# A change to a kernel

A Trainium2 kernel in raw Bass. Each change is traced through the code before it is run; then its result is given, and at the end why.

## The inputs

From the reference program:

~~~python
kernel_name = 'mk_conv_attn_hybrid_d2_conv_nchw256_r4_ddac19'
~~~

The reference program's inputs, by name, type and shape:

~~~text
x: float32 [4, 64, 56, 56]
L0_conv_w1c: float32 [32, 64]
L0_conv_b1c: float32 [32]
L0_conv_w2c: float32 [32, 64]
L0_conv_b2c: float32 [32]
L0_conv_w3c: float32 [64, 64]
L0_conv_b3c: float32 [64]
L0_conv_bn1_g: float32 [32]
L0_conv_bn1_b: float32 [32]
L0_conv_bn1_m: float32 [32]
L0_conv_bn1_v: float32 [32]
L0_conv_cw1: float32 [32, 32]
L0_conv_bn2_g: float32 [32]
L0_conv_bn2_b: float32 [32]
L0_conv_bn2_m: float32 [32]
L0_conv_bn2_v: float32 [32]
L0_conv_cw2: float32 [8, 32]
L0_conv_cw2_b: float32 [8]
L1_attn_att_w: float32 [192]
L1_attn_z_w: float32 [64, 128]
L1_attn_z_b: float32 [64]
L1_attn_r_w: float32 [64, 128]
L1_attn_r_b: float32 [64]
L1_attn_f_w: float32 [64, 128]
L1_attn_f_b: float32 [64]
L1_ffn_Wg: float32 [64, 8]
L1_ffn_bg: float32 [8]
L1_ffn_W1: float32 [8, 64, 256]
L1_ffn_b1: float32 [8, 256]
L1_ffn_W2: float32 [8, 256, 64]
L1_ffn_b2: float32 [8, 64]
~~~

## The kernel

This version passes the check below. Parts that the changes do not touch are left out, as marked.

~~~python
from contextlib import ExitStack
import numpy as np
import concourse.bass as bass
from concourse import mybir
F32 = mybir.dt.float32
F16 = mybir.dt.float16
ALU = mybir.AluOpType
ACT = mybir.ActivationFunctionType
AX = mybir.AxisListType
B, C, H, W = 4, 64, 56, 56
PIX = H * W
PAIRS = B // 2
# ... lines 13 to 15 left out
NH, SP = 8, 8
NQ = 4
ROWS = 8
CH = ROWS * W
NCH = H // ROWS
# ... lines 21 to 30 left out
    at, out = 0, {}
# ... lines 32 to 44 left out
        def sb(name, shape, dt=F32):
            return ctx.enter_context(nc.sbuf_tensor(name, shape, dt))
        def sem(name):
            return ctx.enter_context(nc.semaphore(name))
# ... lines 49 to 57 left out
        half = sb("cp_half", [128, 2])
# ... lines 59 to 77 left out
        def vec(name):
            a = CONV_COLS["vec"][0] + VEC[name]
            return cst[:, a:a + 1]
        def mat(name, i=0, n=128):
            a = CONV_COLS[name][0] + i * n
            return cst[:, a:a + n]
# ... lines 84 to 106 left out
                def link(ins):
                    n[0] += 1
                    ins.then_inc(dve, 1)
                    v.wait_ge(dve, n[0])
# ... lines 111 to 200 left out
def conv_main(nc, x, cst, front, win, x3_dram, x3_sent, conv_out, tres_in, last_in, early_added):
    with ExitStack() as ctx:
        def sb(name, shape, dt=F32):
            return ctx.enter_context(nc.sbuf_tensor(name, shape, dt))
        def psum(name, shape):
            return ctx.enter_context(nc.psum_tensor(name, shape, F32))
        def sem(name):
            return ctx.enter_context(nc.semaphore(name))
# ... lines 209 to 215 left out
        top = sb("cm_top", [128, 2, CH])
# ... lines 217 to 233 left out
        top_done = sem("cm_top_done")
# ... lines 235 to 250 left out
        LAST = STEPS - 1
# ... lines 252 to 254 left out
        def mat(name, n=128):
            a = CONV_COLS[name][0]
            return cst[:, a:a + n]
        def vec(name):
            a = CONV_COLS["vec"][0] + VEC[name]
            return cst[:, a:a + 1]
# ... lines 261 to 268 left out
        with nc.Block() as block:
# ... lines 270 to 387 left out
            def _(act):
# ... lines 389 to 392 left out
                def hidden(s):
# ... lines 394 to 397 left out
                    act.activation(hid[0:n, s % 2, :, :], ps_hid[0:n, :, 0:CH], ACT.Relu,
                                   bias=vec("t2")[0:n]).then_inc(hrelu_done, 1)
                def logits(s):
                    act.wait_ge(logit_done, s + 1)
                    act.activation(lg[:, s % RING, :], ps_lg[:, 0:CH], ACT.Identity,
                                   bias=lane_bias(s)).then_inc(logit_out, 1)
# ... lines 404 to 414 left out
                def sums_out(c):
# ... lines 416 to 419 left out
                    act.copy(cout[:, :, :], ps_acc[:, :, 0:CH]).then_inc(acc_out, 1)
                def place(c):
# ... lines 422 to 426 left out
                    for q in range(NQ):
                        part = slice(32 * q, 32 * q + 32)
                        ins = act.copy(rden_d[part, q, :], rden_q[part, :, :].rearrange("p h n -> p (h n)"))
                    ins.then_inc(rden_placed, 1)
                def widened(c):
# ... lines 432 to 434 left out
                    act.copy(rden[:, :], ps_lg[:, 0:CH]).then_inc(wide_out, 1)
# ... lines 436 to 455 left out
            def _(pe):
                def hidden(s):
# ... lines 458 to 461 left out
                    for q in range(n):
                        for b in range(B):
                            rows = slice(32 * b, 32 * b + 32)
                            ins = pe.matmul(ps_hid[32 * q:32 * q + 32, b, 0:CH], mat("cw1")[rows, 32 * b:32 * b + 32],
                                            diff[rows, s % ND, q, :], start=True, stop=True,
                                            tile_position=(32 * b, 32 * q))
                    ins.then_inc(hid_done, 1)
                def logits(s):
# ... lines 470 to 473 left out
                    if k < 2 and c >= 1:
                        pe.wait_ge(top_done, 2 * (c - 1) + k + 1)
# ... lines 476 to 481 left out
                def rotate(c, turn):
                    pe.wait_ge(run_done, min(N, (c + 1) * STEPS + turn))
                    if turn == 1:
                        pe.wait_ge(top_done, 2 * c + 1)
# ... lines 486 to 493 left out
                def sums(s, hs):
# ... lines 495 to 500 left out
                    for r in range(4):
                        ins = pe.matmul(ps_acc[32 * r:32 * r + 32, hs, 0:CH + EXT], mat("tap_in", 32),
                                        prod[:, hs, r, :], start=(k == 0), stop=(k == STEPS - 1),
                                        tile_position=(0, 32 * r))
# ... lines 505 to 521 left out
TT = 128
NT = -(-PIX // TT)
LAST = PIX - (NT - 1) * TT
GROUP = 4
NG = -(-NT // GROUP)
E, HID = 8, 256
HT = E * HID // 128
EP = E // 2
# ... lines 530 to 535 left out
TVEC = {n: i for i, n in enumerate(["keep", "one", "wa", "wb", "wc", "bz", "br", "bf"])}
# ... lines 537 to 540 left out
def columns_of(k):
    return slice(k * CH, (k + 1) * CH) if isinstance(k, int) else bass.ds(k * CH, CH)
def tile_tokens(n):
    return TT if n < NT - 1 else LAST
def group_tiles(g):
    return range(GROUP * g, min(NT, GROUP * (g + 1)))
def attention(nc, tok, tres, xa, xhat, xT, xs, vh, vl, wa, attn, early_added, last_in, t1_dram, in_t, rden_dram):
    with ExitStack() as ctx:
        def sb(name, shape, dt=F32):
            return ctx.enter_context(nc.sbuf_tensor(name, shape, dt))
        def psum(name, shape):
            return ctx.enter_context(nc.psum_tensor(name, shape, F32))
# ... lines 553 to 573 stand in the diff
        den = sb("at_den", [DP, DN])
        var = sb("at_var", [128, PAIRS, 2 * NT])
        rstd = sb("at_rstd", [128, PAIRS, 2 * NT])
        mhalf = sb("at_mhalf", [128, 2 * NT])
        flat = attn[:, :, :].rearrange("p b n -> p (b n)")
        sq = flat[:, 0:NT * 128].rearrange("p (n c) -> p n c", c=128)
        hi = [attn[:, B - PAIRS + t, :].bitcast(F16)[:, 0:PIX] for t in range(PAIRS)]
        lo = [attn[:, B - PAIRS + t, :].bitcast(F16)[:, PIX:2 * PIX] for t in range(PAIRS)]
        stage = flat[:, 0:2 * CH].rearrange("p (a n) -> p a n", a=2)
        moved_half = flat[:, 2 * CH:4 * CH].rearrange("p (a n) -> p a n", a=2)
        ps_s = psum("at_ps_s", [128, 2, 2, BANK])
        ps_m = psum("at_ps_m", [128, RB, BANK])
        ps_a = psum("at_ps_a", [128, BANK])
        SL = (NT + 1) // 2
# ... lines 588 to 595 stand in the diff
        turned_out = sem("at_turned_out")
        squared = sem("at_squared")
        var_done = sem("at_var_done")
# ... lines 599 to 603 left out
        hi_done = sem("at_hi_done")
# ... lines 605 to 607 left out
        spread = [sem(f"at_spread{b}") for b in range(B)]
        v_done = sem("at_v_done")
        vh_done = sem("at_vh_done")
        vl_done = sem("at_vl_done")
        rough_done = sem("at_rough_done")
        rough_max = sem("at_rough_max")
        top_done = sem("at_top_done")
        top_turned = sem("at_top_turned")
        top_half = sem("at_top_half")
        top_in = sem("at_top_in")
# ... lines 618 to 630 left out
        def mat(name, i=0, n=128):
            a = TOK_COLS[name][0] + i * n
            return tok[:, a:a + n]
        def vec(name):
# ... lines 635 to 661 stand in the diff
            return ps_m[:, g % 2, :] if t == 0 else ps_s[:, 0, g % 2, :]
        def back_bank(t, g):
            if t == 0:
                return ps_a if g % 2 else ps_m[:, RB - 1, :]
            return ps_s[:, 1, g % 2, :]
        def sum_rows(m):
            return slice(64, 128) if m % 2 == 0 else slice(0, 64)
        def group_rows(g):
            return tile_tokens(group_tiles(g)[-1])
        def group_columns(g):
            tiles = group_tiles(g)
            return slice(tiles[0] * TT, tiles[0] * TT + sum(tile_tokens(n) for n in tiles))
        def first_bank(k):
            return ps_s[:, k % 4 // 2, k % 2, 0:CH]
        with nc.Block() as block:
            @block.sync
            def _(sp):
                for t in range(PAIRS):
                    sp.wait_ge(early_added, t + 1)
                    sp.wait_ge(added, t + 1)
# ... lines 682 to 700 stand in the diff
                        sp.dma_start(halves[:, a, :],
                                     stage[64 * a + C - 1:64 * a + C, n % 2, :]
                                     .rearrange("p (a n) -> p a n", n=DN)).then_inc(gathered, 16)
# ... lines 704 to 710 left out
                    sp.dma_start(rden[:, :], rden_dram.broadcast_to([128, CH])).then_inc(rden_in, 16)
                stack(0)
                for i in range(B * NCH):
                    if i >= 2:
                        denominators(*divmod(i - 2, NCH), i - 2)
                    maxima(*divmod(i, NCH))
                    if i == 0:
                        stack(1)
                    if i == (B - 1) * NCH:
                        sp.wait_ge(score_done, 2 * NCH * SL)
# ... lines 721 to 731 stand in the diff
                        w = group_rows(g)
                        rows = slice(2 * GROUP * g, min(2 * NT, 2 * GROUP * (g + 1)))
                        pool.wait_ge(var_done, t * NG + g + 1)
                        pool.tensor_tensor(rstd[0:w, t, rows], var[0:w, t, rows], mhalf[0:w, rows],
                                           ALU.pow).then_inc(rstd_done, 1)
                def finish(m, k, n, par):
                    at = attn[sum_rows(m), 2 * (m // 2) + 1, columns_of(k)]
                    pool.wait_ge(divided, n + 2)
                    pool.wait_ge(half_in, (n + 1) * 16)
                    pool.tensor_tensor(at, stage[sum_rows(m), par, :], moved_half[sum_rows(m), par, :],
# ... lines 742 to 744 left out
                    pool.tensor_tensor(at, at, rden[sum_rows(m), :], ALU.mult).then_inc(divided, 1)
# ... lines 746 to 750 left out
            def _(pe):
                def turn(t, g):
# ... lines 753 to 762 left out
                    ins.then_inc(turned, 1)
                def turn_back(t, g):
# ... lines 765 to 767 left out
                    elif g >= 2:
                        pe.wait_ge(back_out, t * NG + g - 1)
                    for n in group_tiles(g):
                        w = tile_tokens(n)
                        ins = pe.transpose(back_bank(t, g)[:, (n % GROUP) * TT:(n % GROUP) * TT + w],
# ... lines 773 to 809 stand in the diff
                        if s == 0 and isinstance(n, int) and n == 0:
                            pe.wait_ge(prob_zero, 1)
                        elif s == 0:
                            pe.wait_ge(sums_out, n)
                        pe.wait_ge(exp_done, n * SL + s + 1)
# ... lines 815 to 870 stand in the diff
                            if s < NG:
# ... lines 872 to 889 stand in the diff
            @block.scalar
            def _(act):
                def query_half(b, k, u, bank):
# ... lines 893 to 899 stand in the diff
                    for s in range(SL):
                        if step != (0, 0):
                            n = i - 1
                            act.wait_ge(score_done, n * SL + s + 1)
                            if s == SL - 1 and step != (0, 1):
                                act.wait_ge(sum_done, n * SL)
                            elif NP <= s < SL - 1:
                                act.wait_ge(sum_done, n * SL + s - NP + 1)
                            elif s < NP and step != (0, 1):
                                act.wait_ge(sum_done, n * SL + s - NP)
# ... lines 910 to 922 left out
                def turn_out(t, g):
                    tiles = group_tiles(g)
                    w = group_rows(g)
                    here = slice(tiles[0], tiles[-1] + 1)
                    act.wait_ge(turned, t * NG + g + 1)
                    act.copy(xT[0:w, t, here, :].rearrange("p n c -> p (n c)"),
                             turn_bank(t, g)[0:w, 0:128 * len(tiles)])
                    if t > 0:
                        act.wait_ge(var_done, g + 1)
                    act.activation(sq[0:w, here, :].rearrange("p n c -> p (n c)"),
                                   turn_bank(t, g)[0:w, 0:128 * len(tiles)], ACT.Square).then_inc(turned_out, 1)
                def turn_back_out(t, g):
                    at = group_columns(g)
                    bank = back_bank(t, g)[:, 0:at.stop - at.start]
# ... lines 937 to 948 stand in the diff
                    if g >= 2:
                        turn_back_out(0, g - 2)
                act.wait_ge(ready, 1)
                for k in range(NCH):
                    query_half(0, k, k, first_bank(k))
                steps(act, body)
            @block.vector
            def _(v):
                n = [0]
                def link(ins):
                    n[0] += 1
                    ins.then_inc(chain, 1)
                    v.wait_ge(chain, n[0])
                def query_rest(b, k, u, bank):
                    v.wait_ge(vh_done, u + 1)
                    v.scalar_tensor_tensor(out=vl[:, b, columns_of(k)], in0=bank, scalar=vbias[:, :],
                                           in1=vh[:, b, columns_of(k)], op0=ALU.add,
                                           op1=ALU.subtract).then_inc(vl_done, 1)
                def rows(g):
                    return slice(2 * GROUP * g, min(2 * NT, 2 * GROUP * (g + 1)))
                def by_row(tile, g):
                    tiles = group_tiles(g)
# ... lines 971 to 975 left out
                def variance(t, g):
                    w = group_rows(g)
                    v.wait_ge(turned_out, t * NG + g + 1)
                    link(v.tensor_reduce(var[0:w, t, rows(g)], by_row(sq, g), AX.X, ALU.add))
                    v.tensor_scalar(var[0:w, t, rows(g)], var[0:w, t, rows(g)], 1.0 / C, EPS, ALU.mult,
                                    ALU.add).then_inc(var_done, 1)
                def normalize(t, g):
                    at = by_row(xT[:, t, :, :], g)
                    v.wait_ge(rstd_done, t * NG + g + 1)
                    v.tensor_tensor(at, at, rstd[0:group_rows(g), t, rows(g)].unsqueeze(2).broadcast_to(list(at.shape)),
                                    ALU.mult).then_inc(normed, 1)
                def lower(g):
                    at = group_columns(g)
                    v.wait_ge(hi_done, g + 1)
                    v.scalar_tensor_tensor(out=lo[0][:, at], in0=back_bank(0, g)[:, 0:at.stop - at.start],
                                           scalar=vec("keep"), in1=hi[0][:, at], op0=ALU.mult,
                                           op1=ALU.subtract).then_inc(split, 1)
                def second_half(t):
# ... lines 994 to 1005 stand in the diff
                        v.memset(xT[:, t, 0:NT - 1, c], 1.0)
                        ins = v.memset(xT[0:LAST, t, NT - 1:NT, c], 1.0)
                    return ins
# ... lines 1009 to 1022 stand in the diff
                for t in range(PAIRS):
                    add(t)
                for g in range(NG + 3):
                    if g < NG:
                        variance(0, g)
                    if 1 <= g <= NG:
# ... lines 1029 to 1036 stand in the diff
                def block_out(n, par):
                    v.wait_ge(sum_done, n * SL + SL)
                    v.wait_ge(divided, n + 1)
                    v.tensor_copy(stage[:, par, :], ps_a[:, 0:CH]).then_inc(sums_out, 1)
                def invert(n):
                    v.wait_ge(gathered, (n + 1) * 32)
# ... lines 1043 to 1083 stand in the diff
def gates_and_experts(nc, tok, ffn_c, wa, xhat, xT, attn, tres, in_t, t1_dram, out):
    with ExitStack() as ctx:
        def sb(name, shape, dt=F32):
            return ctx.enter_context(nc.sbuf_tensor(name, shape, dt))
        def sem(name):
            return ctx.enter_context(nc.semaphore(name))
        R = NT * 2
# ... lines 1091 to 1113 left out
        part = sb("ge_part", [128, EP, CH])
# ... lines 1115 to 1121 left out
        hi = [own16[t][:, 2, :] for t in range(PAIRS)]
        lo = [own16[t][:, 3, :] for t in range(PAIRS)]
# ... lines 1124 to 1158 left out
        turned = sem("ge_turned")
# ... lines 1160 to 1165 left out
        hi_done = sem("ge_hi_done")
# ... lines 1167 to 1186 left out
        def mat(name, i=0, n=128):
            cols, tile = (FFN_COLS, ffn) if name in FFN_COLS else (TOK_COLS, tok)
            a = cols[name][0] + i * n
            return tile[:, a:a + n]
        def vec(name):
            a = TOK_COLS["tvec"][0] + TVEC[name]
            return tok[:, a:a + 1]
# ... lines 1194 to 1200 left out
        def tokens_of(g):
            tiles = group_tiles(g)
# ... lines 1203 to 1214 left out
        with nc.Block() as block:
            @block.sync
            def _(sp):
                sp.dma_start(ffn[:, :], ffn_c).then_inc(ffn_in, 16)
                sp.dma_start(tres[:, 1, :], t1_dram[1]).then_inc(in_t[1], 16)
                def stack(t, p):
                    sp.wait_ge(split, t * NG + (4 if p == 0 else NG))
                    at = cut(p)
                    for i in range(2):
                        part_i = slice(64 * i, 64 * i + 64)
                        sp.dma_start(own16[t][0:64, i, at], hi[t][part_i, at]).then_inc(stacked[t][p], 16)
# ... lines 1226 to 1228 left out
                def body(b, k, u, before):
                    if (b, k) == (1, NCH - 2):
                        for p in range(2):
                            stack(1, p)
                    sp.wait_ge(res_done, u + 1)
                    i = b % 2
                    sp.dma_start(bass.AP(tensor=out.tensor, offset=b * C * PIX + k * CH, ap=[[PIX, C], [1, CH]]),
                                 tres[64 * i:64 * i + 64, b // 2, columns_of(k)]).then_inc(sent, 16)
# ... lines 1237 to 1481 left out
                def body(b, k, u, before):
                    for j in range(HT):
                        n = order(j // HP2)[j % HP2][0]
                        act.wait_ge(h_done, u * HT + j + 1)
                        if before or j >= NHB:
                            act.wait_ge(o_done, u * EP + j // HP2 - 1)
                        act.activation(hid[:, j % NHB, :], hidden_bank(j)[:, 0:CH], ACT.Gelu,
                                       bias=mat("b1", n, 1)).then_inc(gelu_done, 1)
                        if mixed(b, k):
                            aside(u, j)
# ... lines 1492 to 1494 left out
            def _(v):
                n_dve = [0]
                def link(ins):
                    n_dve[0] += 1
                    ins.then_inc(dve, 1)
                    v.wait_ge(dve, n_dve[0])
# ... lines 1501 to 1514 left out
                def variance(t, g):
                    w = group_rows(g)
                    v.wait_ge(turned_out, t * NG + g + 1)
                    link(v.tensor_reduce(var[0:w, rows_of(g)],
                                         squares(t, g).rearrange("p n (i c) -> p (n i) c", i=2), AX.X, ALU.add))
                    v.tensor_scalar(var[0:w, rows_of(g)], var[0:w, rows_of(g)], 1.0 / C, EPS, ALU.mult,
                                    ALU.add).then_inc(var_done, 1)
                def normalize(t, g):
                    at = by_row(xT[:, t, :, :], g)
                    v.wait_ge(rstd_done, t * NG + g + 1)
                    v.tensor_tensor(at, at, rstd[0:group_rows(g), rows_of(g)].unsqueeze(2).broadcast_to(list(at.shape)),
                                    ALU.mult).then_inc(normed, 1)
# ... lines 1527 to 1531 left out
                def biased(t):
                    v.wait_ge(logits_done, (t + 1) * NG)
                    for a, w in ((0, NT - 1), (NT - 1, NT)):
                        p = TT if a == 0 else LAST
                        bg = mat("bg", 0, 2 * E)[0:p].unsqueeze(1).broadcast_to([p, w - a, 2 * E])
                        ins = v.tensor_tensor(lg[0:p, 2 * a:2 * w, :].rearrange("p (n i) e -> p n (i e)", i=2),
# ... lines 1538 to 1628 left out
                def body(b, k, u, before):
                    for ep in range(EP):
                        v.wait_ge(wide_done, u * EP + ep + 1)
                        if before or ep >= 1:
                            v.wait_ge(part_done, u * EP + ep)
                        v.tensor_copy(wide[:, :], ps_w[:, 0:CH]).then_inc(wide_out, 1)
                        v.wait_ge(o_done, u * EP + ep + 1)
                        v.wait_ge(wide_out, u * EP + ep + 1)
                        if ep == 1 and before:
                            residual(*before, u - 1)
                        if before:
                            v.wait_ge(sum_done, u * 3)
                        v.scalar_tensor_tensor(out=part[:, ep, :], in0=out_bank(b, k, ep)[:, 0:CH], scalar=mat("b2", ep, 1),
                                               in1=wide[:, :], op0=ALU.add,
                                               op1=ALU.mult).then_inc(part_done, 1)
                        if mixed(b, k):
                            aside(u, ep)
# ... lines 1646 to 1681 left out
                def body(b, k, u, before):
                    for n in range(3):
                        pool.wait_ge(part_done, u * EP + n + 2)
                        if n == 2 and before:
                            pool.wait_ge(total_done, u)
                        if n > 0:
                            pool.wait_ge(sum_done, u * 3 + n)
                        out = total[:, n // 2, :]
                        pool.tensor_tensor(out, part[:, 0, :] if n == 0 else total[:, 0, :], part[:, n + 1, :],
                                           ALU.add).then_inc(sum_done, 1)
                        if mixed(b, k):
                            aside(u, n)
# ... lines 1694 to 1700 left out
        at = cols[name][0] + i * a.shape[1]
# ... lines 1702 to 1704 left out
    drop = np.eye(C, dtype=f)
    drop[C - 1, :] = -1.0
    drop[C - 1, C - 1] = 0.0
    put("drop", np.tile(drop, (2, 2)))
# ... lines 1709 to 1736 left out
    v[:, TVEC["keep"]] = np.tile(np.arange(C) < C - 1, 2)
    v[:, TVEC["one"]] = np.tile(np.arange(C) == C - 1, 2)
    a = w["L1_attn_att_w"]
    v[:, TVEC["wa"]] = np.tile(a[:C], 2)
    v[:C, TVEC["wb"]] = a[C:2 * C]
    v[:, TVEC["wc"]] = np.tile(a[2 * C:], 2)
# ... lines 1743 to 1752 left out
        def sb(name, shape):
            return whole.enter_context(nc.sbuf_tensor(name, shape, F32))
# ... lines 1755 to 1759 left out
        wa = sb("wa", [128, 3 * C])
# ... lines 1761 to 1773 left out
        xhat = second_window(win)
        with nc.sbuf_tensor("attn", [128, B, PIX], F32) as attn:
            with nc.sbuf_tensor("vh", [128, B, PIX], F16) as vh, nc.sbuf_tensor("vl", [128, B, PIX], F16) as vl:
# ... lines 1777 to 1784 left out
        at = CONV_COLS[name][0] + i * a.shape[1]
# ... lines 1786 to 1816 left out
    rows = {n: np.tile(w["L0_conv_" + s], B) for n, s in
            (("b1", "b1c"), ("b2", "b2c"), ("g1", "bn1_g"), ("t1", "bn1_b"), ("m1", "bn1_m"), ("v1", "bn1_v"),
             ("g2", "bn2_g"), ("t2", "bn2_b"), ("m2", "bn2_m"), ("v2", "bn2_v"))}
    for s, n in enumerate(("b3a", "b3b")):
        rows[n] = np.broadcast_to(b3[:, s].T, (B, 4, NH)).reshape(128)
# ... lines 1822 to 1841 left out
~~~

## The check

Each version is built for the chip and then run in the instruction-level simulator with its race detector on. The run must end, and the outputs must be finite and agree with the reference within bounds. A version can fail by a data race, a semaphore race, a deadlock, NaN or inf, wrong values, a read of memory that it has not written, or a refusal by the build. The simulator fills memory that was never written with NaN and refuses most reads of bytes that still belong to an earlier tile.

## Change 1, to the kernel above

~~~diff
--- before.py
+++ after.py
@@ -553,21 +553,24 @@
         def sem(name):
             return ctx.enter_context(nc.semaphore(name))
         QT = 4
-        MAXIMA = NT * NCH
-        LAST_ROUGH = 9
-        BLOCK_AT, INVERT_AT = 2, 4
+        HALF_KEYS = (NT - 1) // 2 * TT
+        KEYS = HALF_KEYS // 4
+        PARTS = 8
+        MAXIMA = NT * PARTS
+        SPREAD = 16 * 9
+        BLOCK_AT, INVERT_AT = 5, 13
         RB, TURN_BANK, PROJECT_BANK = 3, 1, 2
         BACK_AFTER = 3
-        TURN_AT, PROJECT_AT = 10, 11
+        PROJECT_AT = 11
         DP, DN = 16, CH // 16
         NP = 3
         prob = sb("at_prob", [128, NP, 2, CH])
         prob_last = sb("at_prob_last", [128, CH])
-        mpart = sb("at_mpart", [TT, QT, NCH])
+        mpart = sb("at_mpart", [TT, NT, PARTS])
         mtop = sb("at_mtop", [TT, QT])
         mrow = sb("at_mrow", [QT, TT], F16)
-        proj = sb("at_proj", [128, 128])
-        proj16 = sb("at_proj16", [128, 2, 2, C], F16)
+        proj = sb("at_proj", [128, C])
+        ones_row = sb("at_ones_row", [2, HALF_KEYS], F16)
         vbias = sb("at_vbias", [128, 1])
         rden = sb("at_rden", [128, CH])
         halves = sb("at_halves", [DP, 2, DN])
@@ -588,8 +591,7 @@
         LAG = 2
         folded = sem("at_folded")
         proj_set = sem("at_proj_set")
-        proj_folded = sem("at_proj_folded")
-        proj_split = sem("at_proj_split")
+        ones_set = sem("at_ones_set")
         added = sem("at_added")
         stored = [sem(f"at_stored{t}") for t in range(PAIRS)]
         turned = sem("at_turned")
@@ -635,27 +637,45 @@
             a = TOK_COLS["tvec"][0] + TVEC[name]
             return tok[:, a:a + 1]
         def tiles(s):
-            return range(2 * s, min(NT, 2 * s + 2))
+            return (s, s + (NT - 1) // 2) if s < SL - 1 else (NT - 1,)
         def prob_of(s):
             return prob_last[:, :].unsqueeze(1) if s == SL - 1 else prob[:, s % NP, :, :]
         def steps(eng, body):
             assert NCH % 2 == 1
             for b in range(B):
-                first = b * MAXIMA
-                two = (QT + QT - 1) * NCH
-                body(b, 0, b * NCH, b % 2, first)
-                body(b, 1, b * NCH + 1, (b + 1) % 2, first + QT * NCH)
+                body(b, 0, b * NCH, b % 2)
+                body(b, 1, b * NCH + 1, (b + 1) % 2)
                 with eng.Fori(0, (NCH - 3) // 2) as pair:
-                    body(b, pair * 2 + 2, pair * 2 + 2 + b * NCH, b % 2, pair * two + (first + two))
-                    body(b, pair * 2 + 3, pair * 2 + 3 + b * NCH, (b + 1) % 2, pair * two + (first + two + QT * NCH))
-                body(b, NCH - 1, (b + 1) * NCH - 1, b % 2, first + MAXIMA - QT * NCH)
-            body(B, 0, B * NCH, B % 2, None)
+                    body(b, pair * 2 + 2, pair * 2 + 2 + b * NCH, b % 2)
+                    body(b, pair * 2 + 3, pair * 2 + 3 + b * NCH, (b + 1) % 2)
+                body(b, NCH - 1, (b + 1) * NCH - 1, b % 2)
+            body(B, 0, B * NCH, B % 2)
         def query_tiles(b, par):
             return QT if (b + par) % 2 == 0 else QT - 1
-        def query_rows(q, a):
-            return LAST if isinstance(q, int) and q == NCH - 1 and a == QT - 1 else TT
-        def slot_of(e, b, par):
-            return min(LAST_ROUGH, e // (query_tiles(b, par) - 1))
+        def plain_steps(body):
+            for b in range(B):
+                for q in range(NCH):
+                    body(b, q, b * NCH + q, (b + q) % 2)
+            body(B, 0, B * NCH, B % 2)
+        def rough_range(b, q):
+            if b == B:
+                return range(0)
+            first = QT * PARTS
+            per = (MAXIMA - first) // (NCH - 1)
+            return range(first + per * (q - 1) if q else 0, first + per * q)
+        def top_tiles(q):
+            first = -(-q * CH // TT)
+            return range(first, min(NT, -(-(q + 1) * CH // TT)))
+        def rough_places(b, q):
+            at = [(s, p) for s in range(SL) for p in ((0, 2) if s % 2 == 0 else (0,))]
+            count = len(rough_range(b, q))
+            return {place: range(j, j + 2) for place, j in zip(at, range(0, count, 2))}
+        def query_rows(a):
+            return LAST if a == NT - 1 else TT
+        def rough_columns(e):
+            return KEYS + LAST if e % PARTS == PARTS - 2 else KEYS
+        def turn_at(q):
+            return 10 if q else 11
         def before(b, q, n):
             return (b - 1, NCH + q - n) if isinstance(q, int) and q < n else (b, q - n)
         def turn_bank(t, g):
@@ -682,19 +702,35 @@
                     sp.dma_start(t1_dram[t], tres[:, t, :]).then_inc(stored[t], 16)
                 def stack(t):
                     sp.wait_ge(stored[t], 16)
+                    sp.wait_ge(ones_set, 1)
+                    sp.wait_ge(turned, (t + 1) * NG)
+                    for i in range(2):
+                        for row in (C - 1, 2 * C - 1):
+                            sp.dma_start(xs[row:row + 1, 2 * t + i, 0:HALF_KEYS],
+                                         ones_row[0:1, :]).then_inc(spread[2 * t + i], 16)
+                        sp.dma_start(xs[C - 1:C, 2 * t + i, 2 * HALF_KEYS:PIX],
+                                     ones_row[0:1, 0:LAST]).then_inc(spread[2 * t + i], 16)
                     sp.wait_ge(split, NG + t)
+                    tail = slice(2 * HALF_KEYS, PIX)
                     for i in range(2):
-                        part = slice(64 * i, 64 * i + 64)
-                        sp.dma_start(xs[0:64, 2 * t + i, :], hi[t][part, :]).then_inc(spread[2 * t + i], 16)
-                        sp.dma_start(xs[64:128, 2 * t + i, :], lo[t][part, :]).then_inc(spread[2 * t + i], 16)
+                        b = 2 * t + i
+                        for half in range(2):
+                            keys = slice(half * HALF_KEYS, (half + 1) * HALF_KEYS)
+                            sp.dma_start(xs[64 * half:64 * half + C - 1, b, 0:HALF_KEYS],
+                                         hi[t][64 * i:64 * i + C - 1, keys]).then_inc(spread[b], 16)
+                            sp.dma_start(xs[64 * half:64 * half + 64, b, HALF_KEYS:2 * HALF_KEYS],
+                                         lo[t][64 * i:64 * i + 64, keys]).then_inc(spread[b], 16)
+                        sp.dma_start(xs[0:C - 1, b, tail], hi[t][64 * i:64 * i + C - 1, tail]).then_inc(spread[b], 16)
+                        sp.dma_start(xs[64:128, b, tail], lo[t][64 * i:64 * i + 64, tail]).then_inc(spread[b], 16)
                 def maxima(b, q):
                     sp.wait_ge(top_half, q + (b * NCH + 1))
                     at = q * CH + C * (q % 2)
                     whole = QT - 1 if q % 2 or q == NCH - 1 else QT
-                    sp.dma_start(vh[127:128, b, at:at + whole * TT].rearrange("p (a t) -> p a t", t=TT),
-                                 mrow[0:whole, :]).then_inc(top_in, 16)
-                    if q == NCH - 1:
-                        sp.dma_start(vh[127:128, b, PIX - LAST:PIX], mrow[whole:QT, 0:LAST]).then_inc(top_in, 16)
+                    for row in (C - 1, 2 * C - 1):
+                        sp.dma_start(vl[row:row + 1, b, at:at + whole * TT].rearrange("p (a t) -> p a t", t=TT),
+                                     mrow[0:whole, :]).then_inc(top_in, 16)
+                        if q == NCH - 1:
+                            sp.dma_start(vl[row:row + 1, b, PIX - LAST:PIX], mrow[whole:QT, 0:LAST]).then_inc(top_in, 16)
                 def denominators(m, k, n):
                     sp.wait_ge(sums_out, n + 1)
                     for a in range(2):
@@ -721,11 +757,12 @@
                         sp.dma_start(tres[:, 0, :], t1_dram[0]).then_inc(in_t[0], 16)
                 for i in range(B * NCH - 2, B * NCH):
                     denominators(*divmod(i, NCH), i)
-                sp.wait_ge(top_in, 16 * (B * NCH + B))
+                sp.wait_ge(top_in, 32 * (B * NCH + B))
                 sp.wait_ge(rden_in, 16 * B * NCH)
             @block.gpsimd
             def _(pool):
                 pool.memset(mhalf[:, :], -0.5).then_inc(mhalf_set, 1)
+                pool.memset(ones_row[:, :], 1.0).then_inc(ones_set, 1)
                 pool.wait_ge(mhalf_set, 1)
                 for t in range(PAIRS):
                     for g in range(NG):
@@ -773,37 +810,46 @@
                                            xT[0:w, t, n, :], mat("ident")[0:w, 0:w])
                     ins.then_inc(back, 1)
                 def project(b, k, bank):
-                    if b == 0:
-                        pe.matmul(bank, proj[:, :], xhat[:, 0, columns_of(k)],
-                                  start=True, stop=True).then_inc(v_done, 1)
-                        return
-                    for h in range(2):
-                        ins = pe.matmul(bank, proj16[:, h, :, :].rearrange("p d c -> p (d c)"), xs[:, b, columns_of(k)],
-                                        start=(h == 0), stop=(h == 1))
+                    image = slice(64 * (b % 2), 64 * (b % 2) + 64)
+                    for copy in range(2):
+                        ins = pe.matmul(bank[64 * copy:64 * copy + 64, :], proj[image, :], xhat[image, b // 2, columns_of(k)],
+                                        start=True, stop=True, tile_position=(64 * (b % 2), 64 * copy))
                     ins.then_inc(v_done, 1)
-                def rough_scores(b, q, i, par, base, e):
-                    a, kb = divmod(e, NCH)
-                    begin = b == 0 and isinstance(q, int) and q == 0
-                    if e >= RB:
-                        pe.wait_ge(rough_max, base + (e - RB + 1))
-                    elif e == TURN_BANK and not begin:
+                def rough_scores(b, q, i, j):
+                    e = rough_range(b, q)[j]
+                    a, part = divmod(e, PARTS)
+                    kb, half = divmod(part, 2)
+                    if j >= RB:
+                        pe.wait_ge(rough_max, b * MAXIMA + e - RB + 1)
+                    elif j == TURN_BANK and i > 0:
                         pe.wait_ge(top_half, i)
-                    elif e == PROJECT_BANK and not begin and before(b, q, 1)[0] in range(B - 1):
+                    elif j == PROJECT_BANK and i > 0 and before(b, q, 1)[0] < B - 1:
                         pe.wait_ge(vl_done, i + NCH)
-                    start = q * CH + (a * TT + (0 if query_tiles(b, par) == QT else C))
-                    w = query_rows(q, a)
-                    queries = slice(start, start + w) if isinstance(q, int) else bass.ds(start, w)
-                    pe.matmul(ps_m[0:w, e % RB, 0:CH], vh[:, b, queries], xs[:, b, kb * CH:(kb + 1) * CH],
-                              start=True, stop=True).then_inc(rough_done, 1)
-                def scores(m, k, n, par, s, a):
-                    if a == 0 and s < SL - 1 and not (isinstance(n, int) and n == 0 and s < 2):
+                    w = query_rows(a)
+                    rows = slice(64 * half, 64 * half + 64)
+                    queries = vh[rows, b, a * TT:a * TT + w]
+                    ins = pe.matmul(ps_m[0:w, j % RB, 0:KEYS], queries, xs[rows, b, kb * KEYS:(kb + 1) * KEYS],
+                                    start=True, stop=True, tile_position=(64 * half, 0))
+                    if part == PARTS - 2:
+                        ins = pe.matmul(ps_m[0:w, j % RB, KEYS:KEYS + LAST], queries, xs[rows, b, 2 * HALF_KEYS:PIX],
+                                        start=True, stop=True, tile_position=(64 * half, 0))
+                    ins.then_inc(rough_done, 1)
+                def scores(m, k, n, par, s, part):
+                    if part == 0 and s < SL - 1 and not (n == 0 and s < 2):
                         pe.wait_ge(exp_done, n * SL + s - 1)
-                    t = tiles(s)[a]
-                    w = tile_tokens(t)
-                    for h, half in enumerate((vh, vl)):
-                        ins = pe.matmul(ps_s[0:w, (s + par) % 2, a, 0:CH], xs[:, m, t * TT:t * TT + w],
-                                        half[:, m, columns_of(k)], start=(h == 0), stop=(h == 1))
-                    if a == len(tiles(s)) - 1:
+                    bank = ps_s[:, (s + par) % 2, :, 0:CH]
+                    if s == SL - 1:
+                        half = vl if part else vh
+                        ins = pe.matmul(bank[0:LAST, 0, :], xs[:, m, 2 * HALF_KEYS:PIX], half[:, m, columns_of(k)],
+                                        start=(part == 0), stop=(part == 1))
+                    else:
+                        for h, half in enumerate((vh, vl)):
+                            for a in range(2):
+                                rows = slice(64 * a, 64 * a + 64)
+                                at = part * HALF_KEYS + s * TT
+                                ins = pe.matmul(bank[:, a, :], xs[rows, m, at:at + TT], half[rows, m, columns_of(k)],
+                                                start=(part + h == 0), stop=(part + h == 2), tile_position=(64 * a, 0))
+                    if part == 1:
                         ins.then_inc(score_done, 1)
                 def sums(m, n, s, a):
                     if a == 0:
@@ -815,56 +861,52 @@
                     t = tiles(s)[a]
                     i = m % 2
                     ins = pe.matmul(ps_a[64 * a:64 * a + 64, 0:CH], xT[:, m // 2, t, 64 * i:64 * i + 64],
-                                    prob_of(s)[:, a, :], start=(t < 2), stop=(t >= NT - 2), tile_position=(0, 64 * a))
+                                    prob_of(s)[:, a, :], start=(s == 0), stop=(s + a == SL - 1), tile_position=(0, 64 * a))
                     if a == len(tiles(s)) - 1:
                         ins.then_inc(sum_done, 1)
                 pe.matmul(ps_s[:, 0, 0, 0:3 * C], mat("drop"), mat("wa", 0, 3 * C), start=True, stop=True)
                 pe.matmul(ps_s[:, 0, 1, 0:1], mat("drop"), vec("wb"), start=True, stop=True).then_inc(folded, 1)
                 for g in range(NG + 2):
-                    if g == 2:
-                        pe.wait_ge(proj_set, 1)
-                        pe.matmul(ps_s[:, 1, 0, 0:C], mat("drop"), proj[:, 0:C], start=True,
-                                  stop=True).then_inc(proj_folded, 1)
                     if g < NG:
                         turn(0, g)
                     if g >= 2:
                         turn_back(0, g - 2)
                 pe.wait_ge(ready, 1)
+                pe.wait_ge(proj_set, 1)
                 pe.wait_ge(back_out, NG)
                 for k in range(NCH):
                     if k >= 4:
                         pe.wait_ge(vl_done, k - 3)
                     project(0, k, first_bank(k))
                 pe.wait_ge(vh_done, NCH)
-                def body(b, q, i, par, base):
-                    step = (b, q) if isinstance(q, int) else None
+                def body(b, q, i, par):
                     m, k = before(b, q, 1)
                     late = before(b, q, 2)[0]
-                    attend = step != (0, 0)
-                    ro = query_tiles(b, par) * NCH if b < B else 0
-                    if step == (0, 1):
+                    attend = i > 0
+                    places = rough_places(b, q)
+                    def rough(place):
+                        for j in places.get(place, ()):
+                            rough_scores(b, q, i, j)
+                    if i == 1:
                         pe.wait_ge(back_out, PAIRS * NG)
-                    if b < B and isinstance(q, int) and q == 0:
-                        pe.wait_ge(spread[b], 32)
+                    if b < B and q == 0:
+                        pe.wait_ge(spread[b], SPREAD)
                     for s in range(SL):
-                        rough = [e for e in range(ro) if slot_of(e, b, par) == s]
                         if attend and s >= LAG + 1 and (s % 2 == 1 or s == SL - 1):
                             for back in range(s - LAG - s % 2, s - LAG + 1):
                                 for a in range(len(tiles(back))):
                                     sums(m, i - 1, back, a)
-                        elif attend and s == 1 and step != (0, 1):
+                        elif attend and s == 1 and i > 1:
                             for back in range(SL - LAG, SL):
                                 for a in range(len(tiles(back))):
                                     sums(late, i - 2, back, a)
-                        if rough:
-                            rough_scores(b, q, i, par, base, rough[0])
-                        for a in range(2):
-                            if attend and a < len(tiles(s)):
-                                if s == 0 and a == 0:
-                                    pe.wait_ge(top_in, i * 16 + 16 * b)
-                                scores(m, k, i - 1, 1 - par, s, a)
-                            if a + 1 < len(rough):
-                                rough_scores(b, q, i, par, base, rough[a + 1])
+                        rough((s, 0))
+                        for part in range(2):
+                            if attend:
+                                if s == 0 and part == 0:
+                                    pe.wait_ge(top_in, 32 * (i + b))
+                                scores(m, k, i - 1, 1 - par, s, part)
+                            rough((s, part + 1))
                         if not attend:
                             if s == 0:
                                 pe.wait_ge(vl_done, NCH)
@@ -872,18 +914,15 @@
                                 turn(1, s)
                             if 0 <= s - BACK_AFTER < NG:
                                 turn_back(1, s - BACK_AFTER)
-                        if s == TURN_AT and b < B:
+                        if b < B and s == turn_at(q):
+                            count = len(top_tiles(q))
                             pe.wait_ge(top_done, i + 1)
-                            pe.transpose(ps_m[0:ro // NCH, TURN_BANK, 0:TT], mtop[:, 0:ro // NCH],
+                            pe.transpose(ps_m[0:count, TURN_BANK, 0:TT], mtop[:, 0:count],
                                          mat("ident")).then_inc(top_turned, 1)
                         if s == PROJECT_AT and b < B - 1:
-                            pe.wait_ge(rough_max, base + ro)
-                            if step == (0, 0):
-                                pe.wait_ge(proj_split, 1)
-                            if isinstance(q, int) and q == 0:
-                                pe.wait_ge(spread[b + 1], 32)
+                            pe.wait_ge(rough_max, b * MAXIMA + rough_range(b, q).stop)
                             project(b + 1, q, ps_m[:, PROJECT_BANK, 0:CH])
-                steps(pe, body)
+                plain_steps(body)
                 for s in range(SL - LAG, SL):
                     for a in range(len(tiles(s))):
                         sums(B - 1, B * NCH - 1, s, a)
@@ -893,7 +932,7 @@
                     act.wait_ge(v_done, u + 1)
                     act.activation(vh[:, b, columns_of(k)], bank, ACT.Identity,
                                    bias=vbias[:, :]).then_inc(vh_done, 1)
-                def body(b, q, i, par, base):
+                def body(b, q, i, par):
                     step = (b, q) if isinstance(q, int) else None
                     if step == (0, 1):
                         act.wait_ge(ready, 2)
@@ -937,12 +976,10 @@
                     act.wait_ge(back, t * NG + g + 1)
                     act.copy(xhat[:, t, at], bank).then_inc(back_out, 1)
                     if t == 0:
-                        act.activation(hi[t][:, at], bank, ACT.Identity, bias=vec("one"),
-                                       scale=vec("keep")).then_inc(hi_done, 1)
+                        act.activation(hi[t][:, at], bank, ACT.Identity, scale=vec("keep")).then_inc(hi_done, 1)
                 def first_half(t):
                     act.wait_ge(back_out, (t + 1) * NG)
-                    act.activation(hi[t], xhat[:, t, :], ACT.Identity, bias=vec("one"),
-                                   scale=vec("keep")).then_inc(hi_done, 1)
+                    act.activation(hi[t], xhat[:, t, :], ACT.Identity, scale=vec("keep")).then_inc(hi_done, 1)
                 for g in range(NG + 2):
                     if g < NG:
                         turn_out(0, g)
@@ -994,12 +1031,6 @@
                     v.wait_ge(hi_done, NG + t)
                     v.scalar_tensor_tensor(out=lo[t], in0=xhat[:, t, :], scalar=vec("keep"), in1=hi[t],
                                            op0=ALU.mult, op1=ALU.subtract).then_inc(split, 1)
-                def split_projection():
-                    v.wait_ge(proj_folded, 1)
-                    both = ps_s[:, 1, 0, 0:C].unsqueeze(1).broadcast_to([128, 2, C])
-                    link(v.tensor_copy(proj16[:, 0, :, :], both))
-                    link(v.tensor_tensor(proj16[:, 1, :, :], both, proj16[:, 0, :, :], ALU.subtract))
-                    v.memset(proj16[:, :, 1, C - 1:C], 0.0).then_inc(proj_split, 1)
                 def ones(t):
                     v.wait_ge(back, (t + 1) * NG)
                     for c in (C - 1, 2 * C - 1):
@@ -1009,14 +1040,9 @@
                 for t in range(PAIRS):
                     link(v.memset(xT[LAST:128, t, NT - 1, :], 0.0))
                 v.memset(prob_last[:, :], 0.0).then_inc(prob_zero, 1)
-                v.memset(mpart[64:128, QT - 1, :], 0.0)
-                link(v.memset(proj[:, :], 0.0))
-                low = slice(0, 64)
-                for d in range(2):
-                    ins = v.tensor_scalar(proj[low, 64 * d:64 * d + 64], mat("drop")[low, 0:64],
-                                          vec("wc")[low], None, ALU.mult)
-                link(ins)
-                v.tensor_copy(proj[low, 63:64], vec("wa")[low]).then_inc(proj_set, 1)
+                v.memset(mpart[64:128, NT - 1, :], 0.0)
+                link(v.tensor_scalar(proj[:, :], mat("drop")[:, 0:C], vec("wc"), None, ALU.mult))
+                v.tensor_copy(proj[:, C - 1:C], vec("wa")).then_inc(proj_set, 1)
                 v.wait_ge(folded, 1)
                 v.tensor_copy(wa[:, :], ps_s[:, 0, 0, 0:3 * C])
                 v.tensor_copy(vbias[:, :], ps_s[:, 0, 1, 0:1]).then_inc(ready, 1)
@@ -1029,8 +1055,6 @@
                         normalize(0, g - 1)
                     if g >= 3:
                         lower(g - 3)
-                    if g == 3:
-                        split_projection()
                 for k in range(NCH):
                     query_rest(0, k, k, first_bank(k))
                 ones(0)
@@ -1043,41 +1067,42 @@
                     v.tensor_tensor(den[:, :], halves[:, 0, :], halves[:, 1, :], ALU.add).then_inc(den_summed, 1)
                     v.wait_ge(den_summed, n + 1)
                     v.reciprocal(den[:, :], den[:, :]).then_inc(inverted, 1)
-                def body(b, q, i, par, base):
-                    step = (b, q) if isinstance(q, int) else None
-                    count = query_tiles(b, par) if b < B else 0
-                    per = max(1, count - 1)
-                    block_at, invert_at = per * BLOCK_AT, per * INVERT_AT + 2
-                    for e in range(count * NCH if b < B else QT * NCH):
-                        a, kb = divmod(e, NCH)
-                        if b < B:
-                            w = query_rows(q, a)
-                            v.wait_ge(rough_done, base + (e + 1))
-                            v.tensor_reduce(mpart[0:w, a, kb:kb + 1], ps_m[0:w, e % RB, 0:CH],
+                def body(b, q, i, par):
+                    chunk = rough_range(b, q)
+                    for j in range(QT * PARTS):
+                        if j < len(chunk):
+                            e = chunk[j]
+                            a, part = divmod(e, PARTS)
+                            w = query_rows(a)
+                            v.wait_ge(rough_done, b * MAXIMA + e + 1)
+                            v.tensor_reduce(mpart[0:w, a, part:part + 1], ps_m[0:w, j % RB, 0:rough_columns(e)],
                                             AX.X, ALU.max).then_inc(rough_max, 1)
-                        if step == (0, 0) and e % per == per - 1:
-                            if e // per < NG:
-                                variance(1, e // per)
-                            if 1 <= e // per <= NG:
-                                normalize(1, e // per - 1)
-                        if e == block_at and step not in ((0, 0), (0, 1)):
+                        if i == 0 and j % 3 == 2:
+                            if j // 3 < NG:
+                                variance(1, j // 3)
+                            if 1 <= j // 3 <= NG:
+                                normalize(1, j // 3 - 1)
+                        if j == BLOCK_AT and i > 1:
                             block_out(i - 2, par)
-                        if e == invert_at and step == (0, 1):
+                        if j == INVERT_AT and i == 1:
                             second_half(1)
-                        if e == invert_at and step not in ((0, 0), (0, 1)):
+                        if j == INVERT_AT and i > 1:
                             invert(i - 2)
-                    if step == (0, 0):
+                    if i == 0:
                         ones(1).then_inc(ready, 1)
                     if b < B:
-                        v.wait_ge(rough_max, base + count * NCH)
-                        v.tensor_reduce(mtop[:, 0:count], mpart[:, 0:count, :], AX.X, ALU.max).then_inc(top_done, 1)
+                        top = top_tiles(q)
+                        count = len(top)
+                        v.wait_ge(rough_max, b * MAXIMA + chunk.stop)
+                        v.tensor_reduce(mtop[:, 0:count], mpart[:, top.start:top.stop, :], AX.X, ALU.max).then_inc(top_done, 1)
                         v.wait_ge(top_turned, i + 1)
-                        if step != (0, 0):
-                            v.wait_ge(top_in, i * 16 + 16 * b)
-                        v.tensor_copy(mrow[0:count, :], ps_m[0:count, TURN_BANK, 0:TT]).then_inc(top_half, 1)
+                        if i > 0:
+                            v.wait_ge(top_in, 32 * (i + b))
+                        v.tensor_scalar(mrow[0:count, :], ps_m[0:count, TURN_BANK, 0:TT], -1.0, None,
+                                        ALU.mult).then_inc(top_half, 1)
                     if b < B - 1:
                         query_rest(b + 1, q, i + NCH, ps_m[:, PROJECT_BANK, 0:CH])
-                steps(v, body)
+                plain_steps(body)
                 last = B * NCH - 1
                 block_out(last, last % 2)
                 invert(last)
~~~

### Trace

1. Hunks in diff order.
 - Constants and tiles: HALF_KEYS, KEYS, PARTS, MAXIMA and SPREAD are set. `mpart` grows, `proj` shrinks, `proj16` goes, `ones_row` arrives.
 - Semaphores: `proj_folded` and `proj_split` go, `ones_set` arrives.
 - Helpers: new `tiles`, `plain_steps`, `rough_range`, `rough_places`, `top_tiles`.
 - sync: `stack` gets a new `xs` layout with nine DMAs per image; `maxima` writes `vl` rows 63 and 127.
 - gpsimd: memset of `ones_row`.
 - PE: `project` reads `xhat`; rough scores and scores are row-tiled; the `spread[b + 1]` wait goes.
 - scalar: `hi` loses its bias.
 - vector: new `proj` setup, unrolled body, negated maxima.

2. Constants. PIX=3136, TT=128, NT=25, LAST=64, SL=13, NG=7. HALF_KEYS=1536, KEYS=384, MAXIMA=200. SBUF growth is 3072 + 688 − 256 − 512 = 2992 bytes per partition; the total cannot be formed.

3. Does `spread` reach SPREAD=144? Per image there are two full ones rows, one tail ones row, four half DMAs and two tail DMAs: 9 × 16 = 144. The wait asks for the full total, so partial completions cannot satisfy it. The destinations are disjoint: ones on rows 63 and 127 of columns 0:1536 and row 63 of the tail; hi on 0:63 and 64:127; lo elsewhere. The ones writes wait for `ones_set` and `turned >= (t+1)*NG`. Where `xs` lives is in omitted lines.

4. Is the score algebra kept? Formerly lo row 63 was 0 − 1 = −1, multiplying +max. Now hi row 63 is 0 with no bias, so lo row 63 is 0, and the ones row multiplies `vh[63] + vl[63]`, with `vl[63]` = −max from the `-1.0` tensor_scalar. For s<12, part 0 gives hi·vh + hi·vl and part 1 gives lo·vh + lo·vl. Start is at part+h=0 and stop at 2, in a separate bank per `a`. At s=12, K=128 covers hi, ones and lo together. Tile pair (s, s+12) matches rows 0:64 and 64:128 of `xs`. The values agree.

5. `project`: `proj[image]` holds drop·wc with column 63 = wa on both halves, since drop, wc and wa are tiled. `xhat[image, b//2]` contains the true channel 63, so no folding is needed. `link` orders the two `proj` writes, and PE waits `proj_set`. The two copies use one row tile and two column tiles of one bank, which the Trainium skill allows.

6. Rough ranges: q=0 gives 0..31, then 28 each: 60, 88, 116, 144, 172, 200. `top_tiles` ends at 4, 7, 11, 14, 18, 21, 25, needing 32, 56, 88, 112, 144, 168, 200 parts. Each is covered. Part 6 adds columns 384:448, and `rough_columns` reads 448 exactly there. The second `start=True` clears bits, not data.

7. Bank reuse. 32 parts take 16 places, ending at (10,0), with the turn at s=11; 28 take 14, ending at (8,2), with the turn at 10. At j>=3 `rough_max` guards. At j<3 the previous step's `top_done` covers bank 0, `top_half` covers bank 1 and `vl_done` covers bank 2. At i=0, bank 2 was last read by `lower`; `spread[0]` follows `split >= NG`, which closes it. Adjacent rough parts of one step change row tile but also change bank, and the waits above order the parts that reuse a bank, so no row-tile collision arises.

8. Deadlock in step (0,0)? Vector at j=2 waits for turn(1,0) at the end of s=0. PE there needs j=3, hence `rough_max` 1, already given. At j=8, s=2 reaches j=9, needing 7, with 9 given. At j=20, s=6 reaches j=21, needing 19, with 21 given. `turn_back(1,0)` at s=3 needs normalize at j=5, which comes earlier. In later steps `block_out(i-2)` at j=5 has its sums issued at s=1 before parts 4 and 5, and PE needs `sums_out` only at s=3. No cycle.

9. `top_in`: 32 per chunk plus 32 per finished image. At (1,0), 7·32 + 32 = 256 = 32·(7+1). At the end it is 1024. Vector waits for it before rewriting `mrow`, so DMAs of different chunks do not mix. The column starts 0, 512, 896, … agree with `top_tiles`. PE waits for it before the chunk's scores.

10. Which ordering went with the deleted `pe.wait_ge(spread[b + 1], 32)`? At (2,0) it waited for `spread[3]`, because `project(3)` read `xs`. The new project reads `xhat`, so PE first waits `spread[3]` at (3,0), through `if b < B and q == 0: pe.wait_ge(spread[b], SPREAD)`. Does anything else depend on those DMAs having ended by then?

11. The sources of `spread[3]`, apart from the ones rows, are `hi[t][64 * i:64 * i + C - 1, keys]` and `lo[t][64 * i:64 * i + 64, keys]` with t=1, i=1: partitions 64..127. `hi[1]` and `lo[1]` are bitcasts of `attn[:, B - PAIRS + t, :]` = `attn[:, 3, :]`. Gpsimd's `finish(m,…)` writes `attn[sum_rows(m), 2 * (m // 2) + 1, columns_of(k)]`; for m=2 that is rows 64:128 of `attn[:, 3]`. These are the same bytes.

12. When does `finish(2, 0)` run? Chunk (2,0) is scored at step (2,1), its block leaves at (2,2), and finish follows on `divided` and `half_in`. PE has by then waited `spread[0]`, `spread[1]` and `spread[2]` only. The printed gpsimd waits, `divided` and `half_in`, descend from PE, vector and later sync DMAs, none of which waits on `spread[3]`. All seven chunks of m=2 start scoring by (3,0); PE's wait there precedes only the last ones.

13. Can queue order supply the edge? The `spread[3]` DMAs are issued from sync before later maxima DMAs whose `top_in` is awaited. The Trainium skill states that HWDGE completion is not FIFO per issuing engine: a later narrow DMA's semaphore says nothing of an earlier one's other engines. One-row maxima DMAs are not evidence that 63- or 64-partition reads have ended. The earlier version had the edge through PE at (2,0) before any m=2 scoring. The remainder of gpsimd's loop is left out; no printed line waits there.

14. Is the same true of other images? `spread[2]` reads rows 0:64 of `attn[:, 3]`, written by m=3, after PE's wait at (2,0): closed. `spread[0]` and `spread[1]` read `attn[:, 2]`, which `finish` never writes: closed.

15. Weighing. Arithmetic, counts, banks and liveness hold. One fault stands: the DMA reads of `hi[1]`/`lo[1]` rows 64:128 against gpsimd's writes for image 2 lost their only printed ordering. In time the reads would long be over, so values should survive; a detector that reasons by semaphores should report it. The forecast is a data race, with doubt over how the detector treats DMAs of one queue and over gpsimd's unseen lines.

Verdict before the run: it fails with a data race (chance of passing: 40 in 100).

### Result

The version passed the check. It also gave the right result on a Trainium2 chip.

## Why change 1 passed

A near version failed with a semaphore race:

~~~text
SemaphoreRace: PE (I-8245) waits for semaphore $181 at_top_in >= 224, which can be met by SP (I-6243) (incremented it to 208), SP (I-6244) (incremented it to 224) and also by SP (I-6245) (incremented it to 240), SP (I-6246) (incremented it to 256): on hardware the wait may pass after either.
~~~

From that version to this one:

~~~diff
--- before.py
+++ after.py
@@ -905,5 +905,5 @@
                             if attend:
                                 if s == 0 and part == 0:
-                                    pe.wait_ge(top_in, 32 * (i + m))
+                                    pe.wait_ge(top_in, 32 * (i + b))
                                 scores(m, k, i - 1, 1 - par, s, part)
                             rough((s, part + 1))
~~~

The near version breaks the count PE waits for before scoring an image's last chunk. `maxima` now sends each chunk's maxima to two rows, `for row in (C - 1, 2 * C - 1)`, at 32 per chunk. At `q == NCH - 1` each row also gets a tail DMA, so that chunk adds 64.

Chunk (0,6) is scored at step (1,0), where i=7, b=1 and m=0. By then `top_in` should hold 6·32 + 64 = 256, which is `32 * (i + b)`. The near version's `32 * (i + m)` gives 224. The four last-chunk DMAs end at 208, 224, 240 and 256, exactly the message's I-6243 to I-6246. A wait for 224 can therefore be met by any mix of them, while row 127 or a tail of `vl` is still unwritten.

For q ≥ 1, m equals b, so the two forms differ only at q=0 (and at the closing step, 1024 against 992).

The rule is in the message and in the Trainium skill's DMA page: where several DMAs in flight share one semaphore, only the full total shows that all data landed. With 256 nothing further is in flight on `top_in`, because the next `maxima` needs a later `top_half`.

The trace in hindsight. Step 13 went wrong. It held that queue order gives nothing, but looked only at the one-row maxima DMAs. What it says of those is true, since a narrow DMA shows nothing of the engines it does not use; it did not look for a later DMA on all 16 engines. The hazard of steps 10 to 12 is earlier DMA reads against later gpsimd writes. For one queue of one engine the skill says that when a later descriptor completes, an earlier one has finished reading.

Sync also issues `sp.dma_start(rden[:, :], rden_dram.broadcast_to([128, CH]))` after `stack(1)`. With 128 outermost on both sides it should use all 16 engines, and `finish` multiplies by that `rden`. Chunks of images 0 and 1 pass through `finish` before image 2's, so the `spread[3]` reads likely ended first. That rests on a wait for `rden_in` in gpsimd lines left out. The deleted `pe.wait_ge(spread[b + 1], 32)` was then likely not the only order, and the data race that step 15 forecast was not reported. How the detector ordered the pair is not shown.

Step 9 counted `top_in` correctly, including the 256 that the near version misses.

To carry over. When a change multiplies the DMAs behind one shared semaphore, recount the total at the step where the last chunk of an image adds extra DMAs. When a wait on DMA reads is dropped, check whether a later 16-engine DMA on the same queue, already waited for, shows those reads ended.
